# A change to a kernel

A Trainium2 kernel in Tile. Each change is traced through the code before it is run; then its result is given, and at the end why.

## The inputs

The reference program's inputs, by name, type and shape:

~~~text
L0_attn_x: float32 [2, 2048, 256]
L0_attn_Wq: float32 [256, 256]
L0_attn_bq: float32 [256]
L0_attn_Wk: float32 [256, 256]
L0_attn_bk: float32 [256]
L0_attn_Wv: float32 [256, 256]
L0_attn_bv: float32 [256]
L0_attn_Wo: float32 [256, 256]
L0_attn_bo: float32 [256]
L0_ffn_w_gate: float32 [704, 256]
L0_ffn_w_up: float32 [704, 256]
L0_ffn_w_down: float32 [256, 704]
~~~

## The kernel

This version passes the check below. Lines that stand in the diff are not repeated here, as marked.

~~~python
from contextlib import ExitStack
import concourse.bass as bass
import concourse.tile as tile
from concourse import mybir
from concourse._compat import with_exitstack
from concourse.masks import make_identity
F32 = mybir.dt.float32
F32R = mybir.dt.float32r
BF16 = mybir.dt.bfloat16
I32 = mybir.dt.int32
AF = mybir.ActivationFunctionType
ALU = mybir.AluOpType
AX = mybir.AxisListType
PSUM = bass.MemoryType.PSUM
P = 128
N_HEAD = 16
HD = 16
SLOT = 32
STRIP = 64
GROUP = 4
NG = N_HEAD // GROUP
NDUO = N_HEAD // 2
AUG = HD + 1
ROPE_BASE = 2500
LN_EPS = 1e-5
NEG = -1.0e30
# ... lines 27 to 45 stand in the diff
    tc: tile.TileContext,
    x: bass.AP,
    wq: bass.AP,
    bq: bass.AP,
    wk: bass.AP,
    bk: bass.AP,
    wv: bass.AP,
    bv: bass.AP,
    wo: bass.AP,
    bo: bass.AP,
    w_gate: bass.AP,
    w_up: bass.AP,
    w_down: bass.AP,
    rope: bass.AP,
    out: bass.AP,
):
    nc = tc.nc
    B, T, E = x.shape
    I = w_gate.shape[0]
    NT = T // P
    NC = T // CH
    KE = E // P
    KI = -(-I // P)
    IH = I // 2
    NBLK = E // P
    DUOS = NDUO // NBLK
    HEADS = N_HEAD // NBLK
    const = ctx.enter_context(tc.tile_pool(name="const", bufs=1))
    qry = ctx.enter_context(tc.tile_pool(name="qry", bufs=2))
    spill = ctx.enter_context(
        tc.tile_pool(name="spill", bufs=4, space=bass.MemoryType.DRAM)
    )
# ... lines 78 to 84 stand in the diff
    ident = const.tile([P, P], F32, name="ident")
    make_identity(nc, ident)
    def triangle(name, sign):
        full = pre.tile([P, 2, P], F32, tag="tri", name="tri")
        nc.gpsimd.memset(full, 0.0)
        for strip in range(2):
            part = full[strip * STRIP : (strip + 1) * STRIP]
            nc.gpsimd.affine_select(
                out=part,
                in_=part,
                compare_op=ALU.is_ge,
                fill=NEG,
                base=0,
                pattern=[[-sign * STRIP, 2], [sign, P]],
                channel_multiplier=-sign,
            )
        t = const.tile([P, 2, P], BF16, name=name)
        nc.vector.tensor_copy(t, full)
        return t
    mask_q = triangle("mask_q", 1)
    mask_k = triangle("mask_k", -1)
    pick_f = pre.tile([P, 2, P], F32, tag="tri", name="pick_f")
    nc.gpsimd.memset(pick_f, 0.0)
    for strip in range(2):
        for half in range(2):
            nc.vector.tensor_copy(
                pick_f[
                    strip * STRIP : (strip + 1) * STRIP,
                    half,
                    half * STRIP : (half + 1) * STRIP,
                ],
                ident[
                    strip * STRIP : (strip + 1) * STRIP,
                    strip * STRIP : (strip + 1) * STRIP,
                ],
            )
    pick = const.tile([P, 2, P], BF16, name="pick")
    nc.vector.tensor_copy(pick, pick_f)
    less = []
    for d in range(2):
        flat = pre.tile([P, P], F32, tag="flat", name="flat")
        nc.gpsimd.memset(flat, 0.0)
        for h in range(2):
            r = STRIP * h + SLOT * d
            nc.gpsimd.memset(flat[r : r + SLOT], -1.0)
        t = const.tile([P, P], F32R, name=f"less{d}")
        nc.vector.tensor_copy(t, flat)
# ... lines 132 to 152 stand in the diff
    nc.scalar.dma_start(bob, bo.partition_broadcast(P))
    kTs, vs = {}, {}
    for c in range(NC):
        for blk in range(NBLK):
            kTs[c, blk] = const.tile([P, DUOS, CH], F32R, name=f"kT{c}_{blk}")
            v = const.tile([P, TPC, HEADS * AUG + HD], F32, name=f"v{c}_{blk}")
            nc.gpsimd.memset(v, 1.0)
            vs[c, blk] = v
    wqkT = const.tile([P, KE, 2, 2, E], F32, name="wqkT")
    wvT = const.tile([P, KE, E], F32, name="wvT")
    woT = const.tile([P, KE, E], F32, name="woT")
    wgT = const.tile([P, KE, I], F32, name="wgT")
    wuT = const.tile([P, KE, I], F32, name="wuT")
# ... lines 166 to 172 stand in the diff
        rstd = pool.tile([P, 1], F32, tag="rstd", name="rstd")
        nc.vector.bn_stats(stats, src)
# ... lines 175 to 180 stand in the diff
        nb = n // BLOCK
        def blocks(t):
            return t.rearrange("p (n k) -> p n k", k=BLOCK)
# ... lines 184 to 205 stand in the diff
        pt = small(KE * E, "ptw").rearrange("p (k r o) -> p k r o", k=KE, r=KE)
        for k in range(KE):
            for r in range(KE):
                nc.tensor.transpose(pt[:, k, r, :], raw[:, r, k * P : (k + 1) * P], ident)
        put(pt.rearrange("p k r o -> p k (r o)"))
    def put_exchanged(i):
        def put(pt):
            nc.scalar.copy(wqkT[:, :, i, 0, :], pt)
            for k in range(KE):
                dst = wqkT[:, k, i, 1, :].rearrange("p (h s e) -> p h s e", s=2, e=HD // 2)
                src = pt[:, k].rearrange("p (h s e) -> p h s e", s=2, e=HD // 2)
                for s in range(2):
# ... lines 218 to 245 stand in the diff
                def put(pt, row=row, col=col, cols=cols):
                    for k in range(0, cols, P):
                        n = min(P, cols - k)
# ... lines 249 to 291 stand in the diff
                        pj[:, half, :],
                        lhsT=wqkT[:, k, i, half, cols],
                        rhs=xnT[:, k, :],
                        start=(k == 0),
                        stop=(k == KE - 1),
                    )
# ... lines 298 to 309 stand in the diff
            for part, src in enumerate((high, t2)):
                nc.sync.dma_start(
                    parts[:, :, part].rearrange("d h e q -> (d h) e q"), src.bitcast(F32)
                )
            dst = (qTs[b, c, blk], kTs[c, blk])[i]
            for h in range(2):
                for half in range(2):
                    at = STRIP * h + SLOT * half
                    if i == 0:
                        src = parts[:, h].rearrange("d s e q -> (s e) d q")
                        nc.sync.dma_start(dst[at : at + SLOT].bitcast(F32), src)
                    else:
                        src = parts[:, h, half].rearrange("d e q -> e d q")
                        for twice in range(2):
                            to = at + HD * twice
                            nc.sync.dma_start(dst[to : to + HD].bitcast(F32), src)
        def values():
            pv = small(CH, "pv").rearrange("p (i o) -> p i o", i=TPC)
            for i in range(TPC):
                for k in range(KE):
                    nc.tensor.matmul(
                        pv[:, i, :],
                        lhsT=xnTs[b, c][:, k, i * P : (i + 1) * P],
                        rhs=wvT[:, k, cols],
                        start=(k == 0),
                        stop=(k == KE - 1),
                    )
            nc.vector.tensor_tensor(
                vs[c, blk][:, :, : HEADS * AUG].rearrange("p i (h e) -> p i h e", e=AUG)[
                    :, :, :, 1:
                ],
                pv.rearrange("p i (h e) -> p i h e", e=HD),
                bvb[:, cols]
                .rearrange("p (h e) -> p h e", e=HD)
                .unsqueeze(1)
# ... lines 345 to 351 stand in the diff
        for half in range(2):
            nc.tensor.matmul(
                sc[:, h, col : col + P],
                lhsT=strips(mask, h, half),
                rhs=strips(pick, h, half),
                start=False,
# ... lines 358 to 364 stand in the diff
            qT = qTs[b, c, g // 2]
            kT = kTs[kc, g // 2]
            if "mx" not in st:
                st["mx"] = att.tile([P, TPC, 2, 2], F32, tag="mx", name="mx")
            if (kc, d) == (0, 0) and c:
                st["parts"] = att.tile([P, 2, 2, NC], F32, tag="parts", name="parts", bufs=3)
            duo = 2 * (g % 2) + d
            cols = CH if kc < c else (i + 1) * P
            sc = ps_s.tile([P, 2, CH], F32, tag="ps", name="sc")
            for h in range(2):
                nc.tensor.matmul(
                    sc[:, h, :cols],
                    lhsT=strips(qT, h, duo, slice(i * P, (i + 1) * P)),
                    rhs=strips(kT, h, duo, slice(0, cols)),
                    start=True,
                    stop=(kc < c),
                )
            if kc == c:
                for h in range(2):
                    masked(sc, h, cols - P, mask_q)
            dst = st["mx"][:, i, :, d : d + 1] if c == 0 else st["parts"][:, :, d, kc : kc + 1]
            nc.vector.tensor_reduce(dst, sc[:, :, :cols], AX.X, ALU.max)
            if c and (kc, d) == (c, 1):
                nc.vector.tensor_reduce(
                    st["mx"][:, i].rearrange("p h d -> p (h d)"),
                    st["parts"][:, :, :, : c + 1].rearrange("p h d k -> p (h d) k"),
# ... lines 391 to 405 stand in the diff
            maxima[b, c, g] = mT
        for i in range(TPC):
# ... lines 408 to 415 stand in the diff
        st = {}
        def offset(j):
            return max(0, j - TPC * c) * P
        def score(j, d):
            qT = qTs[b, c, g // 2]
            kT = kTs[j // TPC, g // 2]
            mT = maxima[b, c, g]
            off = offset(j)
            duo = 2 * (g % 2) + d
            sc = ps_s.tile([P, 2, CH], F32, tag="ps", name="sx")
            ex = exps.tile([P, 2, CH], F32, tag="ex", name="ex")
            st[j, d] = ex
            jj = (j % TPC) * P
            for h in range(2):
                nc.tensor.matmul(
                    sc[:, h, off:],
                    lhsT=strips(kT, h, duo, slice(jj, jj + P)),
                    rhs=strips(qT, h, duo, slice(off, CH)),
                    start=True,
                    stop=False,
                )
            for h in range(2):
                nc.tensor.matmul(
                    sc[:, h, off:],
                    lhsT=strips(less[d], h),
                    rhs=strips(mT, h, slice(off, CH)),
                    start=False,
                    stop=(j < TPC * c),
                )
            if j >= TPC * c:
                for h in range(2):
                    masked(sc, h, off, mask_k)
            nc.scalar.activation(ex[:, :, off:], sc[:, :, off:], AF.Exp, scale=HD**-0.5)
        def weigh(j):
            if j == 0:
                st["av"] = ps_a.tile([P, CH], F32, tag="av", name="av")
            v = vs[j // TPC, g // 2]
            off = offset(j)
            for d in range(2):
                for h in range(2):
                    s = 2 * d + h
                    head = GROUP * (g % 2) + s
                    nc.tensor.matmul(
                        st["av"][SLOT * s : SLOT * (s + 1), off:],
                        lhsT=v[:, j % TPC, head * AUG : head * AUG + SLOT],
                        rhs=st[j, d][:, h, off:],
                        start=(j == 0),
# ... lines 463 to 475 stand in the diff
            nc.vector.reciprocal(den, pt[:, :, :, 0:1])
            if g == 0:
                rows[b, c] = att.tile([P, TPC, E], F32, tag="y", name="y")
            wide = GROUP * HD
            nc.vector.tensor_tensor(
                rows[b, c][:, :, g * wide : (g + 1) * wide].rearrange(
                    "p i (s d) -> p i s d", d=HD
                ),
                pt[:, :, :, 1:AUG],
                den.to_broadcast([P, TPC, GROUP, HD]),
                ALU.mult,
            )
        steps = []
        for j in range(nk):
            for d in range(2):
                steps.append(lambda j=j, d=d: score(j, d))
            if j:
# ... lines 493 to 499 stand in the diff
            pt = small(CH, "pth").rearrange("p (k o) -> p k o", o=P)
            full = min(TPC, (n - k0) // P)
            rest = min(CH, n - k0) - full * P
            for k in range(full + (rest > 0)):
                m = P if k < full else rest
                at = k0 + k * P
                nc.tensor.transpose(pt[:m, k, :], src[:, at : at + m], ident)
            k1 = k0 // P
            nc.scalar.copy(dst[:, k1 : k1 + full, :], pt[:, :full, :])
            if rest:
                nc.scalar.copy(dst[:rest, k1 + full, :], pt[:rest, full, :])
# ... lines 511 to 537 stand in the diff
                for k in range(KE):
                    nc.tensor.matmul(
                        pg[:, half, :IH],
                        lhsT=st["xrT"][:, k, :],
                        rhs=wT[:, k, half * IH : (half + 1) * IH],
                        start=(k == 0),
                        stop=(k == KE - 1),
                    )
            if what == "gate":
                st["h"] = ffn.tile([P, 2, IH], F32, tag="h", name="h")
# ... lines 548 to 558 stand in the diff
                n = min(P, I - k * P)
                nc.tensor.matmul(
                    po,
                    lhsT=st["hrT"][:n, k, :],
                    rhs=wdT[:n, k, :],
                    start=(k == 0),
                    stop=(k == KI - 1),
                )
            res = ffn.tile([P, E], F32, tag="x0", name="res")
# ... lines 568 to 612 stand in the diff
    theta = np.float32(ROPE_BASE) ** (
        np.float32(-2.0) * np.arange(half, dtype=np.float32) / np.float32(HD)
    )
    theta = np.concatenate([theta, theta]).astype(np.float32)
    angle = np.arange(1, t + 1, dtype=np.float32)[:, None] * theta[None, :]
    sign = np.where(np.arange(HD) < half, -1.0, 1.0).astype(np.float32)
    both = np.stack([np.cos(angle), np.sin(angle) * sign], axis=1).astype(np.float32)
    both = both.reshape(t // CH, CH, 2, HD).transpose(3, 0, 2, 1).reshape(HD, -1)
    return np.ascontiguousarray(np.tile(both, (P // HD, 1)))
_INS = [
    "L0_attn_x",
    "L0_attn_Wq",
    "L0_attn_bq",
    "L0_attn_Wk",
    "L0_attn_bk",
    "L0_attn_Wv",
    "L0_attn_bv",
    "L0_attn_Wo",
    "L0_attn_bo",
    "L0_ffn_w_gate",
    "L0_ffn_w_up",
    "L0_ffn_w_down",
]
def kernel(**inputs):
    import numpy as _np
    import concourse.bacc as _bacc
    import concourse.tile as _tile
    from concourse import mybir as _mybir
    from concourse.bass_utils import run_bass_kernel_spmd as _run
    nc = _bacc.Bacc("TRN2", target_bir_lowering=False, num_devices=1)
    given = {name: _np.ascontiguousarray(inputs[name]) for name in _INS}
    shape = given["L0_attn_x"].shape
    given["rope"] = rope_table(shape[1])
    arrays, args = {}, []
    for name, a in given.items():
        arrays[f"in_{name}_dram"] = a
        args.append(
            nc.dram_tensor(
                f"in_{name}_dram", a.shape, _mybir.dt.from_np(a.dtype), kind="ExternalInput"
            ).ap()
        )
    args.append(
        nc.dram_tensor("out_0_dram", shape, _mybir.dt.float32, kind="ExternalOutput").ap()
    )
    with _tile.TileContext(nc) as tc:
        layer_kernel(tc, *args)
    r = _run(nc, [arrays], core_ids=[0])
    return r.results[0]["out_0_dram"]
~~~

## The check

Each version is built for the chip and then run in the instruction-level simulator with its race detector on. The run must end, and the outputs must be finite and agree with the reference within bounds. A version can fail by a data race, a semaphore race, a deadlock, NaN or inf, wrong values, a read of memory that it has not written, or a refusal by the build. The simulator fills memory that was never written with NaN and refuses most reads of bytes that still belong to an earlier tile. Tile gives a tile its slot at its first write; tiles of one tag take their slots in the order in which the code first writes them, while other ready work may be reordered; a deadlock over slots is found when the kernel is built. The race detector takes semaphore waits and drains, with what follows from them, as order. Queue order serves between TensorE's matmuls and transposes, except in the row-tile case below; on another engine it does not order a compute instruction's write after an earlier compute instruction's read, whatever the distance. It also counts as data races, when nothing orders them, two engines on one PSUM bank and 32-partition quadrant, reads included; two matmuls from different row tiles of one tiling mode into one bank and quadrant; and two Pool instructions in which different Q7 cores both read or both write the same 16 partitions, the cores being counted from each operand's start partition. A wait on an engine's compute instruction covers its earlier compute instructions. Most reads of SBUF or PSUM bytes last written under another tensor's name are refused, padding included.

## Change 1, to the kernel above

~~~diff
--- before.py
+++ after.py
@@ -27,19 +27,27 @@
 CH = 512
 TPC = CH // P
 BLOCK = 16
+ORDERED = (
+    mybir.EngineType.PE,
+    mybir.EngineType.DVE,
+    mybir.EngineType.Activation,
+    mybir.EngineType.Pool,
+)
 MAGIC = 1.5 * 2.0**22
 EXPONENT = 0x7F800000
 NUDGE = 1.0 - 1.5 * 2.0**-23
-def spread_out(*lists):
+def merged(*lists):
     lists = [x for x in lists if x]
     done = [0] * len(lists)
+    out = []
     while any(d < len(x) for d, x in zip(done, lists)):
         i = min(
             (i for i in range(len(lists)) if done[i] < len(lists[i])),
             key=lambda i: (done[i] + 0.5) / len(lists[i]),
         )
-        lists[i][done[i]]()
+        out.append(lists[i][done[i]])
         done[i] += 1
+    return out
 @with_exitstack
 def layer_kernel(
     ctx: ExitStack,
@@ -78,7 +86,7 @@
     att = ctx.enter_context(tc.tile_pool(name="att", bufs=2))
     exps = ctx.enter_context(tc.tile_pool(name="exps", bufs=4))
     pre = ctx.enter_context(tc.tile_pool(name="pre", bufs=1))
-    ffn = ctx.enter_context(tc.tile_pool(name="ffn", bufs=1))
+    ffn = ctx.enter_context(tc.tile_pool(name="ffn", bufs=2))
     ps_s = ctx.enter_context(tc.tile_pool(name="ps_s", bufs=3, space=PSUM))
     ps_a = ctx.enter_context(tc.tile_pool(name="ps_a", bufs=1, space=PSUM))
     ps_m = ctx.enter_context(tc.tile_pool(name="ps_m", bufs=1, space=PSUM))
@@ -132,21 +140,19 @@
         less.append(t)
     minus_half = const.tile([P, 1], F32, name="minus_half")
     nc.gpsimd.memset(minus_half, -0.5)
-    mslots = []
-    for i in range(2):
-        t = const.tile([P, TPC, GROUP, SLOT], F32, name=f"mslot{i}")
-        nc.gpsimd.memset(t, 0.0)
-        mslots.append(t)
+    mslots = const.tile([P, TPC, GROUP, SLOT], F32, name="mslots")
+    nc.gpsimd.memset(mslots, 0.0)
     bqk = const.tile([P, 2, 2, NBLK], F32, name="bqk")
+    brows = pre.tile([4 * NBLK, P], F32, tag="flat", name="brows")
     for i, vec in enumerate((bq, bk)):
-        halves = vec.rearrange("(n h s e) -> s h e n", n=NBLK, s=2, e=HD // 2)
-        for h in range(HEADS):
-            for s in range(2):
-                r = h * HD + s * HD // 2
-                for turned in range(2):
-                    nc.scalar.dma_start(
-                        bqk[r : r + HD // 2, i, turned], halves[s ^ turned, h]
-                    )
+        plain = vec.rearrange("(n o) -> n o", n=NBLK)
+        nc.scalar.dma_start(brows[i * NBLK : (i + 1) * NBLK], plain)
+        rows = brows[(2 + i) * NBLK : (3 + i) * NBLK]
+        for s in range(2):
+            nc.scalar.dma_start(
+                rows.rearrange("n (h s e) -> n h s e", s=2, e=HD // 2)[:, :, s],
+                plain.rearrange("n (h s e) -> n h s e", s=2, e=HD // 2)[:, :, 1 - s],
+            )
     bvb = const.tile([P, E], F32, name="bvb")
     bob = const.tile([P, E], F32, name="bob")
     nc.scalar.dma_start(bvb, bv.partition_broadcast(P))
@@ -166,7 +172,31 @@
     wdT = const.tile([P, KI, E], F32, name="wdT")
     def small(cols, name):
         return ps_m.tile([P, CH], F32, tag="pm", name=name)[:, :cols]
-    def layernorm(pool, src, dst):
+    last = {}
+    seen = 0
+    def in_order():
+        nonlocal seen
+        made = nc.cur_bb.bb.instructions
+        new = []
+        for ins in reversed(made):
+            if len(new) == len(made) - seen:
+                break
+            new.append(ins)
+        for ins in reversed(new):
+            if ins.engine not in ORDERED:
+                continue
+            if ins.engine in last:
+                tc.add_manual_dep(
+                    ins,
+                    last[ins.engine],
+                    mybir.DependencyInfo(
+                        mybir.DependencyClass.NoSync, mybir.DependencyReason.DATA
+                    ),
+                    reason="order of tracing",
+                )
+            last[ins.engine] = ins.name
+        seen = len(made)
+    def deviation(pool, src):
         stats = pool.tile([P, 6], F32, tag="stats", name="stats")
         mv = pool.tile([P, 2], F32, tag="mv", name="mv")
         ve = pool.tile([P, 1], F32, tag="ve", name="ve")
@@ -175,6 +205,8 @@
         nc.vector.bn_aggr(mv, stats)
         nc.gpsimd.tensor_scalar(ve, mv[:, 1:2], LN_EPS, 1.0, ALU.add, ALU.mult)
         nc.gpsimd.tensor_tensor(rstd, ve, minus_half, ALU.pow)
+        return mv, rstd
+    def normed(dst, src, mv, rstd):
         nc.vector.tensor_scalar(dst, src, mv[:, 0:1], rstd, ALU.subtract, ALU.mult)
     def fp4(src):
         r, n = src.shape
@@ -184,22 +216,25 @@
         def spread(t):
             return t.unsqueeze(2).to_broadcast([r, nb, BLOCK])
         scale = ffn.tile([P, nb], F32, tag=f"scale{n}", name="scale")[:r]
-        inv = ffn.tile([P, nb], F32, tag=f"inv{n}", name="inv")[:r]
-        step = ffn.tile([P, n], F32, tag=f"step{n}", name="step")[:r]
-        nc.vector.tensor_reduce(
-            scale, blocks(src), AX.X, ALU.max, apply_absolute_value=True
-        )
-        nc.vector.tensor_scalar(scale, scale, 1.0 / 6.0, 1e-12, ALU.mult, ALU.max)
-        nc.vector.reciprocal(inv, scale)
-        nc.gpsimd.tensor_scalar(inv, inv, NUDGE, 1.0, ALU.mult, ALU.mult)
-        nc.gpsimd.tensor_tensor(blocks(src), blocks(src), spread(inv), ALU.mult)
-        nc.vector.tensor_scalar(
-            step.bitcast(I32), src.bitcast(I32), EXPONENT, None, ALU.bitwise_and
-        )
-        nc.vector.tensor_scalar(step, step, 1.0, MAGIC, ALU.max, ALU.mult)
-        nc.gpsimd.tensor_tensor(src, src, step, ALU.add)
-        nc.gpsimd.tensor_tensor(src, src, step, ALU.subtract)
-        nc.gpsimd.tensor_tensor(blocks(src), blocks(src), spread(scale), ALU.mult)
+        def scaled():
+            inv = ffn.tile([P, nb], F32, tag=f"inv{n}", name="inv")[:r]
+            nc.vector.tensor_reduce(
+                scale, blocks(src), AX.X, ALU.max, apply_absolute_value=True
+            )
+            nc.vector.tensor_scalar(scale, scale, 1.0 / 6.0, 1e-12, ALU.mult, ALU.max)
+            nc.vector.reciprocal(inv, scale)
+            nc.gpsimd.tensor_scalar(inv, inv, NUDGE, 1.0, ALU.mult, ALU.mult)
+            nc.gpsimd.tensor_tensor(blocks(src), blocks(src), spread(inv), ALU.mult)
+        def rounded():
+            step = ffn.tile([P, n], F32, tag="step", name="step", bufs=1)[:r]
+            nc.vector.tensor_scalar(
+                step.bitcast(I32), src.bitcast(I32), EXPONENT, None, ALU.bitwise_and
+            )
+            nc.vector.tensor_scalar(step, step, 1.0, MAGIC, ALU.max, ALU.mult)
+            nc.gpsimd.tensor_tensor(src, src, step, ALU.add)
+            nc.gpsimd.tensor_tensor(src, src, step, ALU.subtract)
+            nc.gpsimd.tensor_tensor(blocks(src), blocks(src), spread(scale), ALU.mult)
+        return scaled, rounded
     def load_transposed(w, put):
         raw = pre.tile([P, KE, E], F32, tag="t1", name="wraw")
         nc.sync.dma_start(raw, w.rearrange("(r p) i -> p r i", p=P))
@@ -218,28 +253,34 @@
                     nc.scalar.copy(dst[:, :, s], src[:, :, 1 - s])
         return put
     def load_rounded(w, row, rows, col, cols, put):
-        raw = ffn.tile([P, E], F32, tag="xn", name="wr")
-        nc.sync.dma_start(raw[:rows, :cols], w[row : row + rows, col : col + cols])
-        fp4(raw[:rows, :cols])
-        pt = small(KE * P, "ptr").rearrange("p (k o) -> p k o", k=KE)
-        for k in range(0, cols, P):
-            n = min(P, cols - k)
-            nc.tensor.transpose(
-                pt[:n, k // P, :rows], raw[:rows, k : k + n], ident[:rows, :rows]
-            )
-        put(pt)
-    def weight_steps():
-        steps = [lambda: load_transposed(wo, lambda pt: nc.scalar.copy(woT, pt))]
+        st = {}
+        def load():
+            raw = ffn.tile([P, E], F32, tag="xn", name="wr")[:rows, :cols]
+            nc.sync.dma_start(raw, w[row : row + rows, col : col + cols])
+            st["raw"] = raw
+            st["scaled"], st["rounded"] = fp4(raw)
+        def turn():
+            pt = small(KE * P, "ptr").rearrange("p (k o) -> p k o", k=KE)
+            for k in range(0, cols, P):
+                n = min(P, cols - k)
+                nc.tensor.transpose(
+                    pt[:n, k // P, :rows], st["raw"][:, k : k + n], ident[:rows, :rows]
+                )
+            put(pt)
+        return [
+            (0, load),
+            (3, lambda: st["scaled"]()),
+            (2, lambda: st["rounded"]()),
+            (4, turn),
+        ]
+    def weight_items():
+        items = []
         for w, wT in ((w_gate, wgT), (w_up, wuT)):
             for row in range(0, I, P):
                 rows = min(P, I - row)
                 def put(pt, wT=wT, row=row, rows=rows):
                     nc.scalar.copy(wT[:, :, row : row + rows], pt[:, :, :rows])
-                steps.append(
-                    lambda w=w, row=row, rows=rows, put=put: load_rounded(
-                        w, row, rows, 0, E, put
-                    )
-                )
+                items.append(load_rounded(w, row, rows, 0, E, put))
         for row in range(0, E, P):
             for col in range(0, I, E):
                 cols = min(E, I - col)
@@ -249,43 +290,49 @@
                         nc.scalar.copy(
                             wdT[:n, (col + k) // P, row : row + P], pt[:n, k // P, :]
                         )
-                steps.append(
-                    lambda row=row, col=col, cols=cols, put=put: load_rounded(
-                        w_down, row, P, col, cols, put
-                    )
-                )
-        return steps
+                items.append(load_rounded(w_down, row, P, col, cols, put))
+        return items
     xnTs, qTs = {}, {}
     def norm_steps(b, c):
-        def norm(i):
+        st = {}
+        def load(i):
             t = c * TPC + i
             if i == 0:
                 xnTs[b, c] = pre.tile([P, KE, CH], F32, tag="xnT", name="xnT")
-            xin = pre.tile([P, E], F32, tag="xin", name="xin", bufs=2)
-            nc.sync.dma_start(xin, x[b, t * P : (t + 1) * P, :])
-            xn = pre.tile([P, E], F32, tag="xn", name="xn")
-            layernorm(pre, xin, xn)
+            st[i] = pre.tile([P, E], F32, tag="xin", name="xin", bufs=2)
+            nc.sync.dma_start(st[i], x[b, t * P : (t + 1) * P, :])
+        def spread(i):
+            st[i] = st[i], *deviation(pre, st[i])
+        def norm(i):
+            src, *by = st[i]
+            st[i] = pre.tile([P, E], F32, tag="xn", name="xn")
+            normed(st[i], src, *by)
+        def turn(i):
             pt = small(KE * P, "ptx").rearrange("p (k o) -> p k o", k=KE)
             for k in range(KE):
-                nc.tensor.transpose(pt[:, k, :], xn[:, k * P : (k + 1) * P], ident)
+                nc.tensor.transpose(pt[:, k, :], st[i][:, k * P : (k + 1) * P], ident)
             nc.scalar.copy(xnTs[b, c][:, :, i * P : (i + 1) * P], pt)
-        return [lambda i=i: norm(i) for i in range(TPC)]
+        steps = []
+        for i in range(TPC + 3):
+            for what, lag in ((turn, 3), (norm, 2), (spread, 1), (load, 0)):
+                if 0 <= i - lag < TPC:
+                    steps.append((1, lambda what=what, at=i - lag: what(at)))
+        return steps
     def project_steps(b, c, blk):
         cols = slice(blk * P, (blk + 1) * P)
         st = {}
-        def turned(i):
+        def begin():
+            st["cs"] = pre.tile([P, 2, CH], F32, tag="cs", name="cs")
+            nc.sync.dma_start(
+                st["cs"].rearrange("p s q -> p (s q)"),
+                rope[:, c * 2 * CH : (c + 1) * 2 * CH],
+            )
+            qTs[b, c, blk] = qry.tile([P, DUOS, CH], F32R, tag="qT", name="qT")
+        def product(i):
             xnT = xnTs[b, c]
-            if i == 0:
-                st["cs"] = pre.tile([P, 2, CH], F32, tag="cs", name="cs")
-                nc.sync.dma_start(
-                    st["cs"].rearrange("p s q -> p (s q)"),
-                    rope[:, c * 2 * CH : (c + 1) * 2 * CH],
-                )
-                qTs[b, c, blk] = qry.tile([P, DUOS, CH], F32R, tag="qT", name="qT")
             pj = ps_s.tile([P, 2, CH], F32, tag="ps", name="pj")
             t1 = pre.tile([P, CH], F32, tag="t1", name="t1")
             t2 = pre.tile([P, CH], F32R, tag="t2", name="t2")
-            high = pre.tile([P, CH], F32R, tag="high", name="high")
             for half in range(2):
                 for k in range(KE):
                     nc.tensor.matmul(
@@ -298,12 +345,16 @@
                 nc.vector.scalar_tensor_tensor(
                     (t1, t2.bitcast(F32))[half],
                     pj[:, half, :],
-                    bqk[:, i, half, blk : blk + 1],
+                    bqk[:, half, i, blk : blk + 1],
                     st["cs"][:, half, :],
                     ALU.add,
                     ALU.mult,
                 )
             nc.gpsimd.tensor_tensor(t1, t1, t2.bitcast(F32), ALU.add)
+            st["turned"] = t1, t2
+        def laid_out(i):
+            t1, t2 = st["turned"]
+            high = pre.tile([P, CH], F32R, tag="high", name="high")
             nc.scalar.copy(high, t1)
             nc.gpsimd.tensor_tensor(t2, t1, high.bitcast(F32), ALU.subtract)
             parts = spill.tile([DUOS, 2, 2, HD, CH], F32, tag="parts", name="parts")
@@ -345,7 +396,14 @@
                 .to_broadcast([P, TPC, HEADS, HD]),
                 ALU.add,
             )
-        return [lambda i=i: turned(i) for i in range(2)] + [values]
+        return [
+            (0, begin),
+            (4, lambda: product(1)),
+            (4, lambda: laid_out(1)),
+            (1, values),
+            (2, lambda: product(0)),
+            (4, lambda: laid_out(0)),
+        ]
     def strips(t, h, *rest):
         return t[(slice(STRIP * h, STRIP * (h + 1)), *rest)]
     def masked(sc, h, col, mask):
@@ -358,7 +416,7 @@
                 stop=(half == 1),
             )
     maxima = {}
-    def max_steps(n, b, c, g):
+    def max_steps(b, c, g):
         steps = []
         st = {}
         def one(i, kc, d):
@@ -391,15 +449,15 @@
                     AX.X,
                     ALU.max,
                 )
-        def place():
-            slots = mslots[n % 2]
+        def split():
             mx = st["mx"].rearrange("p i h d -> p i (h d)")
-            nc.vector.tensor_copy(slots[:, :, :, 0].bitcast(F32R), mx)
-            nc.vector.tensor_tensor(slots[:, :, :, 1], mx, slots[:, :, :, 0], ALU.subtract)
+            nc.vector.tensor_copy(mslots[:, :, :, 0].bitcast(F32R), mx)
+            nc.vector.tensor_tensor(mslots[:, :, :, 1], mx, mslots[:, :, :, 0], ALU.subtract)
+        def turn():
             pt = small(CH, "ptm").rearrange("p (i q) -> p i q", i=TPC)
             for i in range(TPC):
                 nc.tensor.transpose(
-                    pt[:, i, :], slots[:, i].rearrange("p s d -> p (s d)"), ident
+                    pt[:, i, :], mslots[:, i].rearrange("p s d -> p (s d)"), ident
                 )
             mT = att.tile([P, CH], F32R, tag="mT", name="mT")
             nc.scalar.copy(mT, pt.rearrange("p i q -> p (i q)"))
@@ -408,8 +466,7 @@
             for kc in range(c + 1):
                 for d in range(2):
                     steps.append(lambda i=i, kc=kc, d=d: one(i, kc, d))
-        steps.append(place)
-        return steps
+        return steps, split, turn
     rows = {}
     def value_steps(b, c, g):
         nk = TPC * (c + 1)
@@ -463,13 +520,14 @@
                         stop=(j == nk - 1),
                     )
         def close():
-            avs = att.tile([P, CH], F32, tag="avs", name="avs", bufs=1)
-            nc.scalar.copy(avs, st["av"])
+            st["avs"] = att.tile([P, CH], F32, tag="avs", name="avs", bufs=1)
+            nc.scalar.copy(st["avs"], st["av"])
+        def divide():
             pt = small(CH, "pty").rearrange("p (i s d) -> p i s d", i=TPC, s=GROUP)
             for i in range(TPC):
                 nc.tensor.transpose(
                     pt[:, i].rearrange("p s d -> p (s d)"),
-                    avs[:, i * P : (i + 1) * P],
+                    st["avs"][:, i * P : (i + 1) * P],
                     ident,
                 )
             den = att.tile([P, TPC, GROUP, 1], F32, tag="den", name="den")
@@ -493,7 +551,7 @@
                 steps.append(lambda j=j: weigh(j - 1))
         steps.append(lambda: weigh(nk - 1))
         steps.append(close)
-        return steps
+        return steps, divide
     def transposed(src, dst):
         n = src.shape[1]
         for k0 in range(0, n, CH):
@@ -511,27 +569,34 @@
     def ffn_steps(b, c, i):
         st = {}
         t = c * TPC + i
+        def load():
+            st["x0"] = ffn.tile([P, E], F32, tag="x0", name="x0")
+            nc.sync.dma_start(st["x0"], x[b, t * P : (t + 1) * P, :])
+        def turn_attended():
+            nc.gpsimd.tensor_tensor(st["x0"], st["x0"], bob, ALU.add)
+            st["yT"] = ffn.tile([P, KE, P], F32, tag="xT", name="yT")
+            transposed(rows[b, c][:, i, :], st["yT"])
         def attended():
-            xin = ffn.tile([P, E], F32, tag="x0", name="x0")
-            nc.sync.dma_start(xin, x[b, t * P : (t + 1) * P, :])
-            nc.gpsimd.tensor_tensor(xin, xin, bob, ALU.add)
-            yT = ffn.tile([P, KE, P], F32, tag="xT", name="yT")
-            transposed(rows[b, c][:, i, :], yT)
             po = small(E, "po")
             for k in range(KE):
                 nc.tensor.matmul(
-                    po, lhsT=yT[:, k, :], rhs=woT[:, k, :], start=(k == 0), stop=(k == KE - 1)
-                )
-            x1 = ffn.tile([P, E], F32, tag="x1", name="x1")
-            nc.vector.tensor_tensor(x1, po, xin, ALU.add)
-            st["x1"] = x1
-        def quantised():
-            xn = ffn.tile([P, E], F32, tag="xn", name="xf")
-            layernorm(ffn, st["x1"], xn)
-            fp4(xn)
-            xrT = ffn.tile([P, KE, P], F32, tag="xT", name="xrT")
-            transposed(xn, xrT)
-            st["xrT"] = xrT
+                    po,
+                    lhsT=st["yT"][:, k, :],
+                    rhs=woT[:, k, :],
+                    start=(k == 0),
+                    stop=(k == KE - 1),
+                )
+            st["x1"] = ffn.tile([P, E], F32, tag="x1", name="x1")
+            nc.vector.tensor_tensor(st["x1"], po, st["x0"], ALU.add)
+            st["by"] = deviation(ffn, st["x1"])
+        def scaled():
+            st["xn"] = ffn.tile([P, E], F32, tag="xn", name="xf")
+            normed(st["xn"], st["x1"], *st["by"])
+            first, st["rounded"] = fp4(st["xn"])
+            first()
+        def turn_normed():
+            st["xrT"] = ffn.tile([P, KE, P], F32, tag="xT", name="xrT")
+            transposed(st["xn"], st["xrT"])
         def gated(wT, what):
             pg = ps_s.tile([P, 2, CH], F32, tag="ps", name="pg")
             for half in range(2):
@@ -548,11 +613,13 @@
                 nc.scalar.activation(st["h"], pg[:, :, :IH], AF.Silu)
             else:
                 nc.vector.tensor_tensor(st["h"], pg[:, :, :IH], st["h"], ALU.mult)
-        def rounded():
-            h = st["h"].rearrange("p a n -> p (a n)")
-            fp4(h)
-            st["hrT"] = ffn.tile([P, KI, P], F32, tag="hrT", name="hrT")
-            transposed(h, st["hrT"])
+        def scaled_gated():
+            st["hf"] = st["h"].rearrange("p a n -> p (a n)")
+            first, st["rounded"] = fp4(st["hf"])
+            first()
+        def turn_gated():
+            st["hrT"] = ffn.tile([P, KI, P], F32, tag="hrT", name="hrT", bufs=1)
+            transposed(st["hf"], st["hrT"])
         def down():
             po = small(E, "pd")
             for k in range(KI):
@@ -568,45 +635,92 @@
             nc.vector.tensor_tensor(res, po, st["x1"], ALU.add)
             nc.sync.dma_start(out[b, t * P : (t + 1) * P, :], res)
         return [
-            attended,
-            quantised,
-            lambda: gated(wgT, "gate"),
-            lambda: gated(wuT, "up"),
-            rounded,
-            down,
+            (0, load),
+            (3, turn_attended),
+            (1.5, attended),
+            (3, scaled),
+            (2, lambda: st["rounded"]()),
+            (4, turn_normed),
+            (1.5, lambda: gated(wgT, "gate")),
+            (2, lambda: gated(wuT, "up")),
+            (2, scaled_gated),
+            (3, lambda: st["rounded"]()),
+            (6, turn_gated),
+            (2.5, down),
         ]
     order = [(b, c) for b in range(B) for c in range(NC)]
-    def projected(n):
+    slots = NG * len(order)
+    def run(steps):
+        for step in steps:
+            step()
+            in_order()
+    def placed(steps, lo, hi):
+        lags = [lag for lag, _ in steps]
+        lags[0] = 0
+        at, out = 0, []
+        for lag, step in zip(lags, (step for _, step in steps)):
+            at += lag
+            out.append((lo + (hi - lo) * at / max(sum(lags), 1), step))
+        return out
+    place = [0]
+    for k in range(len(order)):
+        for _ in range(NG):
+            place.append(place[-1] + order[k][1] + 1)
+    main = []
+    left, before, divides = [], [], []
+    for n in range(slots + 1):
+        now, end = [], []
+        if n < slots:
+            now, split, turn = max_steps(*order[n // NG], n % NG)
+            end = [split]
+        lead = now[: min(3, len(now) // 2)]
+        steps = lead[:1] + left + lead[1:] + divides[n - 2 : n - 1] * (n > 1)
+        steps += merged(now[len(lead) :], before) + end
+        if n < slots:
+            left = [turn]
+            before, divide = value_steps(*order[n // NG], n % NG)
+            divides.append(divide)
+        else:
+            steps.append(divides[-1])
+        lo = place[min(n, slots)]
+        hi = place[n + 1] if n < slots else lo + NC
+        main += [(lo + (hi - lo) * i / len(steps), step) for i, step in enumerate(steps)]
+    side = []
+    def chunk_place(k):
+        return place[min(NG * k, slots)]
+    for n in range(slots):
+        k, rest = divmod(n + 1, NG)
+        if rest % 2 == 0 and 0 < n and k < len(order):
+            side += placed(project_steps(*order[k], rest // 2), place[n], place[n + 1] - 0.3)
         k, rest = divmod(n + 2, NG)
-        steps = norm_steps(*order[k]) if rest == 0 and k < len(order) else []
-        k, rest = divmod(n + 1, NG)
-        if rest % 2 == 0 and k < len(order):
-            steps += project_steps(*order[k], rest // 2)
-        return steps
+        if rest == 0 and k < len(order):
+            side += placed(norm_steps(*order[k]), place[n], place[n + 1])
+    items = weight_items()
+    share = 2.0 * NG / len(items)
+    for i, steps in enumerate(items):
+        side += placed(steps, i * share, (i + 2) * share)
+    ahead = [2.2, 4.2, 7.2, 10.2, 12.2, 14.3, 17.2]
+    behind = ahead[1:] + [20.2]
+    for k, (lo, hi) in enumerate(zip(ahead, behind)):
+        share = (hi - lo) / TPC
+        for i in range(TPC):
+            at = (lo + i * share) * NG
+            side += placed(ffn_steps(*order[k], i), at, at + 1.3 * share * NG)
     load_transposed(wq, put_exchanged(0))
     load_transposed(wk, put_exchanged(1))
+    pt = small(4 * NBLK, "ptb")
+    nc.tensor.transpose(pt, brows, ident[: 4 * NBLK, : 4 * NBLK])
+    nc.scalar.copy(bqk.rearrange("p a b c -> p (a b c)"), pt)
+    run(step for _, step in norm_steps(*order[0]))
     load_transposed(wv, lambda pt: nc.scalar.copy(wvT, pt))
-    for n in (-2, -1):
-        for step in projected(n):
-            step()
-    print("FREE", __import__("concourse.tile").tile.free_sbuf_bytes_per_partition(tc)); weights = weight_steps()
-    before = []
-    slots = NG * len(order)
-    for n in range(slots + 1):
-        k, g = divmod(n, NG)
-        beside = projected(n)
-        if n < NG:
-            share = -(-len(weights) // NG)
-            beside += weights[n * share : (n + 1) * share]
-        if n > NG:
-            done, i = divmod(n - NG - 1, NG)
-            beside += ffn_steps(*order[done], i)
-        now = max_steps(n, *order[k], g) if n < slots else []
-        spread_out(now, before, beside)
-        before = value_steps(*order[k], g) if n < slots else []
+    for blk in range(NBLK):
+        run(step for _, step in project_steps(*order[0], blk))
+    load_transposed(wo, lambda pt: nc.scalar.copy(woT, pt))
+    run(step for _, step in sorted(main + side, key=lambda at: at[0]))
+    tail = []
     for i in range(TPC):
-        for step in ffn_steps(*order[-1], i):
-            step()
+        tail += placed(ffn_steps(*order[-1], i), 12 * i, 12 * i + 32)
+    run(step for _, step in sorted(tail, key=lambda at: at[0]))
 def rope_table(t):
     import numpy as np
     half = HD // 2
~~~

### Trace

1. The diff, hunk by hunk.
 - `ORDERED` is added, and `spread_out` becomes `merged`, which returns a list.
 - Pool `ffn` goes from `bufs=1` to 2.
 - Two `mslots` become one. `bqk` is filled from `brows` (tag "flat") by a PE transpose and indexed `[:, half, i, blk]`.
 - `in_order` adds NoSync edges. `layernorm` splits into `deviation` and `normed`.
 - `fp4` returns two closures, with tag "step" at `bufs=1`.
 - `load_rounded`, `norm_steps` and `project_steps` return (lag, step) pairs.
 - `max_steps` returns `split` and `turn`; `value_steps` returns `divide`.
 - `ffn_steps` has twelve lagged steps, with tags x0, x1, xT, xn, h and hrT (`bufs=1`).
 - The driver sorts `main + side` by place, then runs a sorted `tail`.

2. Shapes. E = 16·16 = 256, so KE = 2 and NBLK = 2. `ahead` has 7 entries and `order[-1]` goes to the tail, so there are 8 chunks. The value 20.2 fits B=2, NC=4 (2·(1+2+3+4) = 20). Hence `place[4]=4, place[8]=12, place[12]=24, place[16]=40, place[20]=44`, up to 80.

3. `bqk`. Row (2·turned+i)·NBLK+n of `brows` holds the plain or half-exchanged bias. `4 * NBLK` = 8 rows are all written by DMAs: rows 0–3 plain, and rows 4–7 in two interleaved halves s = 0, 1. The transpose gives [128, 8]; `"p a b c -> p (a b c)"` with a = turned, b = i, c = n matches `bqk[:, half, i, blk : blk + 1]`. The PSUM source is read by ScalarE, which the Trainium skill allows. Closed.

4. `mslots`, one buffer. `split` ends slot n and `turn` is second in slot n+1, before the next `split`. Lanes 2 to 31 keep the memset 0.0. Closed by `left = [turn]`.

5. `in_order`. After each step, every new instruction on PE, DVE, Activation or Pool gets an edge to `last[ins.engine]`. The scheduler therefore can no longer move a DVE instruction ahead of one traced earlier. Consequence: if a new tile's first write is traced on an engine before the last access of the tile whose slot it needs, and that access is on the same engine, neither can go. Each tag has to be counted in trace order.

6. Projections. Is order[0] projected twice? Before the main run, `for blk in range(NBLK)` does blk 0 and 1. At n = 1, `divmod(2, 4)` = (0, 2), `0 < n` holds, and `project_steps(*order[0], 1)` is placed again. The same values are rewritten into `kTs[0, 1]`, and a third qT tile appears with 2 buffers. The second qT has no later reader, so its slot can be free; only a strictly rotating allocator would want the first one's slot. Left open, since the allocator's choice is not shown. The values agree.

7. Weight items. "xn" has 2 buffers; item i spans `i * share` to `(i + 2) * share`. Item i's `turn` ties with item i+2's `load`, and the stable sort puts `turn` first. If rounding reversed that, the waiting instruction would be a sync-queue DMA, which `ORDERED` leaves out, so `turn` could still proceed. Closed.

8. Does `turn_attended` in the main run follow the last `divide` of its chunk? The lags with the first set to 0 are 0, 3, 1.5, 3, 2, 4, 1.5, 2, 2, 3, 6, 2.5, summing to 30.5.
 - Chunk 0: divide of slot 3 at n = 5, near 6; load at 8.8. Fine.
 - Chunk 2: divide of slot 11 at n = 13, near 28.2; load at 28.8. Fine.
 - Chunk 3: divide of slot 15 at n = 17, `lo` = 41, `hi` = 42. `now` has 8 steps, `before` 13, plus `left`, one divide and `split`: 24 steps. The divide is index 4, at 41.167. The ffn tile starts at 10.2·4 = 40.8 and spans 1.3·0.5·4 = 2.6, so `turn_attended` is at 40.8 + 2.6·3/30.5 = 41.056.
 So `transposed(rows[b, c][:, i, :], st["yT"])` is traced before columns 192 to 255 of that row tile are written. Tag "y" has 2 buffers, so those bytes hold an earlier chunk's rows. This would give wrong values when simulated.

9. Main-run x1. A tile's successor starts 1/1.3 of a span later, and the one after at 1.54 spans. By then the first tile's `down` is traced, so at most two x1 tiles live. Closed.

10. The tail: `placed(ffn_steps(*order[-1], i), 12 * i, 12 * i + 32)`. Step places for tile i:
 - `attended`: 12i + 32·4.5/30.5 = 12i + 4.72.
 - `turn_normed`: 12i + 14.16; `gate`: 12i + 15.74; `turn_gated`: 12i + 29.38.
 - `down`: 12i + 32.
 hrT (one buffer): written 29.38, done 32, next 41.38. Fine. h: written 15.74, done 29.38, third tile at 39.74. Fine. x0: third load at 24, first free at 4.72; res_0 at 32 follows x0_1's use at 16.72. Fine.

11. x1 in the tail, with `tag="x1"` and 2 buffers from `ffn`. Written by `nc.vector.tensor_tensor(st["x1"], po, st["x0"], ALU.add)`, last read by `nc.vector.tensor_tensor(res, po, st["x1"], ALU.add)`. x1_0 lives from 4.72 to 32, x1_1 from 16.72 to 44, and x1_2 is first written at 24 + 4.72 = 28.72. At 28.72 both slots are held. Could the DVE run `down(0)` first? The edge from `in_order` puts `down(0)`'s add after the earlier traced add of `attended(2)`. That add waits for a slot that only `down(0)` or `down(1)` frees. Both are DVE instructions traced later: a cycle.

12. Weighing. Step 11 is independent of timing, because both sides are DVE instructions chained by the edges, and a slot deadlock is found at build. Step 8 also looks certain but would be met only in simulation, after a build that does not finish. Step 6 could only add another deadlock. The forecast is a deadlock at build over x1 in the tail.

Verdict before the run: it deadlocks (chance of passing: 4 in 100).

### Result

The version deadlocked.

~~~text
DeadlockException: Deadlock detected!
Tile pth_15924 (needed by I-15925, InstMatmult from kernel.py::564) is waiting for a slot of tag 'pm' of pool 'ps_m' (bufs=1); all of that tag's slots are held by po_15910.
Tile x1_15913 (needed by I-15914, InstTensorTensor from kernel.py::590) is waiting for a slot of tag 'x1' (without tag= or offset=, a tile's tag is its name) of pool 'ffn' (bufs=2); all of that tag's slots are held by x1_15798, x1_15846.
If the tiles on a line above must be live at the same time, raise bufs= for their tag or give some of them another tag.
  line 771, in kernel: with _tile.TileContext(nc) as tc:
~~~

## Trying a fix

Step 11 found it: I-15914 is `attended(2)`'s add, and x1_15798 and x1_15846 wait for `down(0)` and `down(1)`. po_15910 feeds that add, so pth_15924 queues behind it. The tail needs a wider stagger; step 8's early read needs `ahead` moved.

~~~diff
--- before.py
+++ after.py
@@ -700,5 +700,5 @@
     for i, steps in enumerate(items):
         side += placed(steps, i * share, (i + 2) * share)
-    ahead = [2.2, 4.2, 7.2, 10.2, 12.2, 14.3, 17.2]
+    ahead = [2.2, 4.2, 7.2, 10.3, 12.2, 14.3, 17.2]
     behind = ahead[1:] + [20.2]
     for k, (lo, hi) in enumerate(zip(ahead, behind)):
@@ -720,5 +720,5 @@
     tail = []
     for i in range(TPC):
-        tail += placed(ffn_steps(*order[-1], i), 12 * i, 12 * i + 32)
+        tail += placed(ffn_steps(*order[-1], i), 14 * i, 14 * i + 32)
     run(step for _, step in sorted(tail, key=lambda at: at[0]))
 def rope_table(t):
~~~

The third x1 is now first written at 32.72, after `down(0)` at 32; the fourth at 46.72, after 46. Tags x0, xT, h and hrT also fit, and no bytes are added. Chunk 3's ffn starts at 41.2, after the divide at 41.167, and its last y read near 47.14 precedes the slot's reuse past 48. The simulator has not yet seen this version, so a hidden race or wrong value remains the main risk. Chance of passing: 84 in 100.

The patched version passed the check.

The pass shows that the patched version builds, where a slot deadlock would be found, and runs clean in the simulator; it was not run on a chip. It cures the fault without adding memory or edges, but gives up some overlap between tail tiles; a third x1 buffer, if SBUF has room for it, would be the other place to mend. The move of `ahead` to 10.3 was not run alone, so the recount supports it and no run proves it.

## Why change 1 failed

The rule, from the message: a tile waits while all slots of its tag are held, so the last use of at least one holder must be able to go without the waiting write. It cannot where every such use depends on that write, by an edge of `in_order` or through another tile's slot. The earlier tail ran each tile to its end, which protected the buffers.

For the second fault: the bytes of a row tile that a reader takes must be written by instructions traced before that reader. No program is built, so nothing reaches a chip.

The trace in hindsight. Step 11 decided it, and its 4.72, 28.72, 32 and 44 recount correctly. It missed a second circle in the message: the product waiting for that add keeps the single `pm` slot, and the transpose that needs the slot, likely the first tile's `turn_gated` at 29.38, precedes the `down` that would free x1. This circle needs no edge on VectorE.

Step 8's second fault recounts too: 41.056 against a divide at 41.167. The patched version starts that chunk at 41.2; the early read itself was not run. The pass settles step 6's open doubt: the repeated projection stays there harmlessly. Step 7's equal places also stay in the patched version and pass. Step 2's B=2, NC=4 was inferred.

To carry over. When a sequential loop is turned into overlapping placed steps, compute for each tag the place of first write and last read, and compare the number live at once with `bufs`, in the tail as well as in the main run. Where more are live than there are buffers, see whether a last use that frees a slot can still go before the waiting write. Check too whether a single-slot PSUM tile waits on that tag, and whether each reader is placed after the last write of what it reads.
